# A change to a kernel

A Trainium2 kernel in raw Bass. Each change is traced through the code before it is run; then its result is given, and at the end why.

## The inputs

From the reference program:

~~~python
kernel_name = 'mk_flamingo_gated_d1_seqx_r4_2bcc33'
~~~

The reference program's inputs, by name, type and shape:

~~~text
x: float32 [8, 256, 512]
ctx_2048: float32 [8, 256, 512]
mask_Bx1x2048_fk1: float32 [8, 1, 512]
g_xattn: float32 [1]
g_ffn: float32 [1]
L0_xattn_Wq: float32 [256, 256]
L0_xattn_bq: float32 [256]
L0_xattn_Wk: float32 [256, 256]
L0_xattn_bk: float32 [256]
L0_xattn_Wv: float32 [256, 256]
L0_xattn_bv: float32 [256]
L0_ffn_Wr: float32 [32, 512]
L0_ffn_U: float32 [32, 512, 16]
L0_ffn_V: float32 [32, 16, 512]
L0_ffn_attr: float32 [32, 32]
L0_ffn_Wa: float32 [1, 32]
~~~

## The kernel

This version passes the check below. Parts that the changes do not touch are left out, as marked.

~~~python
import concourse.bass as bass
from concourse import mybir
from contextlib import ExitStack
F32 = mybir.dt.float32
F32R = mybir.dt.float32r
ALU = mybir.AluOpType
ACT = mybir.ActivationFunctionType
AX_X = mybir.AxisListType.X
B, C, T = 8, 256, 512
D = 16
HG = 4
NG = 4
NT = T // 128
NC = C // 128
# ... lines 15 to 36 left out
def build(nc, x, ctx_, mask, mask_cols, mask_quads, g_x, g_f, wqT, wkT, wvT, bq, bk, bv, wu, v2, attr, wa, out):
    with ExitStack() as st_:
# ... lines 39 to 50 left out
        wq_lo, wq_hi = sb("wq_lo", [128, NC, C], F32R), sb("wq_hi", [128, NC, C], F32R)
# ... lines 52 to 75 left out
        xn_hi, xn_lo = sb("xn_hi", [128, NC, T], F32R), sb("xn_lo", [128, NC, T], F32R)
# ... lines 77 to 146 left out
        def parts_of(b, ct, hi, lo, place):
            if isinstance(b, int) and b == 0 and ct == 1:
                return first_second_half[place:place + 2]
# ... lines 150 to 158 left out
        max_banks = st_.enter_context(nc.psum_tensor("max_banks", [128, 3, 512], F32))
        max_bank = [max_banks[:, i] for i in range(3)]
        exp_banks = st_.enter_context(nc.psum_tensor("exp_banks", [128, 2, 512], F32))
        pv_bank = bank("pv_bank")
        pair_banks = st_.enter_context(nc.psum_tensor("pair_banks", [128, 2, 512], F32))
        bankA, bankB = pair_banks[:, 0], pair_banks[:, 1]
# ... lines 165 to 192 left out
        q_proj, k_proj, v_proj = sem("q_proj"), sem("k_proj"), sem("v_proj")
# ... lines 194 to 201 left out
        xn_done, xn_hi_done, ctx_hi_done, h_done = (
            sem(n) for n in ("xn_done", "xn_hi_done", "ctx_hi_done", "h_done"))
        q_biased, k_biased, q_hi_done, k_hi_done = (
            sem(n) for n in ("q_biased", "k_biased", "q_hi_done", "k_hi_done"))
# ... lines 206 to 228 left out
        def wait_apart(eng, place, *waits):
            for s, value in waits:
                wait(eng, s, value)
            eng.memset(carrier[0:1, place:place + 1], 0.0)
# ... lines 233 to 239 left out
        def max_bank_of(g, u):
            return max_bank[MAX_BANKS[g * UNITS + u]]
# ... lines 242 to 473 left out
        def _(pool):
# ... lines 475 to 502 left out
            def low_xn(b, ct):
                pool.wait_ge(xn_hi_done, b * 2 + (ct + 1))
                low_part(pool, xn_lo[:, ct], x_sb[:, ct], xn_hi[:, ct], xn_split)
# ... lines 506 to 594 left out
            def mask_q(b, ct):
                pool.wait_ge(q_biased, b * 2 + (ct + 1))
# ... lines 597 to 739 left out
        def _(act):
# ... lines 741 to 750 left out
            def high_xn(b, ct):
                act.wait_ge(xn_done, b * 2 + (ct + 1))
                wait(act, q_proj, b * 2)
                act.activation(xn_hi[:, ct], x_sb[:, ct], ACT.Copy).then_inc(xn_hi_done, 1)
# ... lines 755 to 762 left out
            def bias_q(b, ct, bank=bankB):
# ... lines 764 to 768 left out
                act.activation(qf[:], bank[:], ACT.Identity, bias=bq_sb[:, ct:ct + 1], scale=0.25)\
                   .then_inc(q_biased, 1)
# ... lines 771 to 819 left out
            high_weights(q_consts, 32, wq_sb, wq_hi[:], wq_hi_done)
            bias_k(0, 0, bankA)
# ... lines 822 to 831 left out
            bias_k(0, 1, bankA)
# ... lines 833 to 841 left out
            act.activation(first_max_T[:], bankA[0:2 * UNITS, 0:128], ACT.Copy).then_inc(first_max_copied, 1)
# ... lines 843 to 848 left out
            def body(b, first, last, inputs_left):
                hW, hX, hY = b * 2 - 2, b * 2 - 1, b * 2
                for n in range(SLOTS):
                    g, s = divmod(n, NT)
                    if n == 2 and first:
                        bias_q(b + 1, 0, bankA)
# ... lines 855 to 860 left out
                    if n == 7 and not last:
                        bias_q(b + 1, 1, bankA)
# ... lines 863 to 875 left out
                    if n == 14 and inputs_left:
                        bias_q(b + 2, 0, bankA)
# ... lines 878 to 925 left out
            act.activation(zT[:], bankA[:], ACT.Copy).then_inc(zT_copied, 1)
            exp_scores(B * 2 - 1)
        @block.vector
        def _(dve):
# ... lines 930 to 998 left out
            def split_hT(h):
                dve.wait_ge(hT_hi_done, h + 1)
                dve.tensor_tensor(hT_lo[:], bankA[:], hT_hi[:].bitcast(F32), ALU.subtract).then_inc(hT_split, 1)
# ... lines 1002 to 1050 left out
            low_part(dve, xn_lo[:, 0], x_sb[:, 0], xn_hi[:, 0], xn_split)
# ... lines 1052 to 1054 left out
            low_part(dve, xn_lo[:, 1], x_sb[:, 1], xn_hi[:, 1], xn_split)
            dve.wait_ge(wq_hi_done, 1)
            low_part(dve, wq_lo[:], wq_sb, wq_hi[:], wq_split)
# ... lines 1058 to 1062 left out
            dve.wait_ge(q_biased, 1)
# ... lines 1064 to 1174 left out
            def last_hT(h):
                dve.wait_ge(h_T, h + 1)
                dve.wait_ge(ffn_in, h)
                dve.tensor_copy(hT_hi[:], bankA[:]).then_inc(hT_hi_done, 1)
                split_hT(h)
            def last_scores(h):
                dve.wait_ge(ffn_in, h + 1)
                dve.wait_ge(z_done, h)
                dve.tensor_copy(hU[:, PAD:PAD + E_], max_bank[0][:, 0:E_]).then_inc(hU_done, 1)
# ... lines 1184 to 1190 left out
            def last_z(h):
# ... lines 1192 to 1194 left out
                for bank, start, s0, s1 in ((max_bank[0], E_, 0, E_FIRST), (max_bank[1], 0, E_FIRST, E_)):
                    count = s1 - s0
                    dve.tensor_tensor(z[:, s0 * R:s1 * R].rearrange("p (s r) -> p s r", r=R),
                                      bank[:, start:start + count * R].rearrange("p (s r) -> p s r", r=R),
                                      gs[:, s0:s1].unsqueeze(2).to_broadcast([128, count, R]), ALU.mult)\
                       .then_inc(z_done, 1)
            def last_zT(h):
                dve.wait_ge(z_T, h + 1)
                dve.wait_ge(ffn_out, h)
                dve.tensor_copy(zT_hi[:], bankA[:]).then_inc(zT_hi_done, 1)
                dve.wait_ge(zT_hi_done, h + 1)
                dve.tensor_tensor(zT_lo[:], bankA[:], zT_hi[:].bitcast(F32), ALU.subtract).then_inc(zT_split, 1)
# ... lines 1207 to 1237 left out
        def _(pe):
            released = {"A": (z_done, 0), "B": (z_done, 0)}
            banks = {"A": bankA, "B": bankB}
# ... lines 1241 to 1269 left out
            def tiles(parts, count, cols=slice(None)):
                return [[t[:, c, cols] for c in range(count)] for t in parts]
            def column_tiles(parts):
                return [[t[:, k * 128:(k + 1) * 128] for k in range(NT)] for t in parts]
            def project_q(b, ct, name="B"):
                pe.wait_ge(xn_split, b * 2 + 2)
                take(name, q_biased, b * 2 + (ct + 1))
                product(banks[name][:], tiles((wq_hi, wq_lo), NC, slice(ct * 128, (ct + 1) * 128)),
                        tiles((xn_hi, xn_lo), NC), q_proj)
            def project_k(b, ct, name="B"):
                pe.wait_ge(ctx_split, b * 2 + 2)
                take(name, k_biased, b * 2 + (ct + 1))
                product((bankA if name == "A" else bankB)[:], tiles((wk_hi, wk_lo), NC, slice(ct * 128, (ct + 1) * 128)),
# ... lines 1283 to 1289 left out
            def project_qk(b, ct, phase):
                if phase == 0:
                    pe.wait_ge(xn_split, b * 2 + 2)
                    pe.wait_ge(ctx_split, b * 2 + 2)
                    take_pair((q_biased, b * 2 + ct + 1), (k_biased, b * 2 + ct + 1))
                cols = slice(ct * 128, (ct + 1) * 128)
                sides = (((wq_hi, wq_lo), (xn_hi, xn_lo)), ((wk_hi, wk_lo), (ctx_hi, ctx_lo)))
                terms = [(lambda i, rows, c=c, a=a: sides[i][0][a][rows, c, cols], lambda i, rows, c=c, r=r: sides[i][1][r][rows, c])
                         for c in range(NC) for a, r in ((0, 0), (0, 1), (1, 0))]
                row_tiles(phase, (bankA, bankB), terms, qk_half, b * 2 + ct - 1, (q_proj, k_proj))
# ... lines 1300 to 1325 left out
                    wait(pe, max_done, (b * NG + g) * UNITS + (v + 1 - max_bank_age(g, v)))
                    rows = slice(e * 64, e * 64 + K_MAX)
                    pe.matmul(max_bank_of(g, v)[:], qa[rows, g, p, tt * 128:(tt + 1) * 128], ka[rows, g, p],
                              start=True, stop=True).then_inc(max_logits, 1)
            def exp_pair(b, g, s, p, last):
                if s == 0 and p == 0:
                    pe.wait_ge(max_loaded[g], b * 32 + (32 if g else 64))
                n = g * NT + s
                pair = ((b * NG + g) * NT + s) * PAIRS + p
                if isinstance(b, int) and b == 0 and n == 0 and p == 0:
                    pe.wait_ge(v_biased_done, 2)
                if two_pairs(n - 1, last):
                    pe.wait_ge(exp_done, pair - 1)
                elif p and two_pairs(n, last):
                    pe.wait_ge(max_done, B * NG * UNITS)
                else:
                    wait(pe, exp_done, pair)
                banks = logit_banks(n, p, last)
                for e in range(2):
                    rows = slice(e * 64, e * 64 + K_EXP)
                    pe.matmul(banks[:, e], ka[rows, g, p, s * 128:(s + 1) * 128], qa[rows, g, p],
                              start=True, stop=True).then_inc(exp_logits, 1)
            def probs_v(b, g, s):
                G = b * NG + g
                pe.wait_ge(exp_done, (G * NT + s + 1) * PAIRS)
                if s == 0:
                    pe.wait_ge(v_ready, G + 1)
                    wait(pe, pv_T, G)
                for j in range(HG):
                    mm = pe.matmul(pv_bank[32 * j:32 * j + 32], v_ext[:, g, s, j], probs[:, s % 2, j],
                                   start=(s == 0), stop=(s == NT - 1), skip_group_check=True)
                mm.then_inc(pv_step, 1)
            def transpose4(dst, tiles, done):
                for k in range(NT):
                    mm = pe.transpose(dst[:, k * 128:(k + 1) * 128], tiles(k), ident[:])
                mm.then_inc(done, 1)
            def turn_rows(src, start, done):
                pe.matmul(pair_banks[:, 0, start:start + 64], wq_hi[0:64, 0, 0:128], wq_hi[0:64, 0, 0:64], start=True, stop=True)
                for k in range(NT):
                    for r in range(2):
                        rows = slice(r * 64, r * 64 + 64)
                        mm = pe.transpose(pair_banks[:, r, start + k * 64:start + (k + 1) * 64],
                                          src[rows, k * 128:(k + 1) * 128], ident[rows, rows])
                mm.then_inc(done, 1)
            def transpose_h(h):
                pe.wait_ge(h_done, h + 1)
                take_pair((hT_copied, h + 1))
                turn_rows(h_sb, 0, h_T)
            def transpose_z(h):
                pe.wait_ge(z_done, h + 1)
                take_pair((zT_copied, h + 1))
                turn_rows(z, HALF, z_T)
            def ffn_first(h, phase):
                if phase == 0:
                    pe.wait_ge(hT_split, h + 1)
                    pe.wait_ge(wu_split, NT)
                    take_pair((hU_done, h + 1))
                terms = [(lambda i, rows, k=k, a=a: a[rows, k * 128:(k + 1) * 128],
                          lambda i, rows, k=k, r=r: r[rows, k, i * FHALF:(i + 1) * FHALF])
                         for k in range(NT) for a, r in ((hT_hi, wu_hi), (hT_hi, wu_lo), (hT_lo, wu_hi))]
                row_tiles(phase, (bankA[:, 0:FHALF], bankB[:, 0:FHALF]), terms, ffn_first_half, h + 1, (ffn_in, None))
            def ffn_second(h, phase):
                if phase == 0:
                    pe.wait_ge(zT_split, h + 1)
                    pe.wait_ge(v2_split, NT)
                    take_pair((y_done, h + 1))
                terms = [(lambda i, rows, k=k, a=a: a[rows, k * 128:(k + 1) * 128],
                          lambda i, rows, k=k, r=r: r[rows, k, i * HALF:(i + 1) * HALF])
                         for k in range(NT) for a, r in ((zT_hi, v2_hi), (zT_hi, v2_lo), (zT_lo, v2_hi))]
                row_tiles(phase, (bankA[:, 0:HALF], bankB[:, 0:HALF]), terms, ffn_second_half, h + 1, (ffn_out, None))
            def low_last_product(dst, lhs, rhs, low_ready, done):
                (lhs_hi, lhs_lo), (rhs_hi, rhs_lo) = lhs, rhs
                count = len(lhs_hi)
                for k in range(count):
                    pe.matmul(dst, lhs_hi[k], rhs_hi[k], start=(k == 0), stop=False)
                    pe.matmul(dst, lhs_hi[k], rhs_lo[k], start=False, stop=False)
                pe.wait_ge(*low_ready)
                for k in range(count):
                    mm = pe.matmul(dst, lhs_lo[k], rhs_hi[k], start=False, stop=(k == count - 1))
                mm.then_inc(done, 1)
# ... lines 1406 to 1414 stand in the diff
                take("B", q_biased, 1)
                for n, (c, w, r) in enumerate(steps):
                    if n == 0:
                        pe.wait_ge(wq_hi_done, 1)
                    if n in (0, 2):
                        pe.wait_ge(xn_split, c + 1)
                    if n == 4:
                        pe.wait_ge(wq_split, 1)
                    mm = pe.matmul(bankB[:], w[:, c, 0:128], r[:, c], start=(n == 0), stop=(n == len(steps) - 1))
                mm.then_inc(q_proj, 1)
            pe.wait_ge(wk_split, 1)
            project_k(0, 0, "A")
            project_first_q()
            project_k(0, 1, "A")
            project_q(0, 1)
            pe.wait_ge(wv_split, 1)
            project_first_v(0)
            project_first_v(1)
            for m in range(PAIR_UNITS):
                max_pair(0, 0, m)
            pe.wait_ge(ident_ready, 7)
            pe.wait_ge(max_parts, 1)
            take("A", first_max_copied, 1)
            pe.transpose(bankA[0:2 * UNITS, 0:128], neg_max_parts[:].bitcast(F32), ident[:]).then_inc(first_max_turned, 1)
            for m in range(EARLY):
                max_pair(0, 1, m)
            pe.wait_ge(padded, 2)
            def body(b, first, last, inputs_left):
                hV, hW, hX, hY = b * 2 - 3, b * 2 - 2, b * 2 - 1, b * 2
                second = isinstance(b, int) and b == 1
                if first:
                    pair_free[:] = [(first_max_copied, 1), (q_biased, 2)]
                elif second:
                    pair_free[:] = [(hT_copied, 1)]
                else:
                    pair_free[:] = [(y_done, hV + 1)]
                for n in range(SLOTS):
                    g, s = divmod(n, NT)
                    maxima(b, n, 0, first, last)
                    exp_pair(b, g, s, 0, last)
                    if two_pairs(n, last):
                        exp_pair(b, g, s, 1, last)
                    if s or g or not first:
                        probs_v(*((b, g) if s else before(b, g)), (s - 1) % NT)
                    if n == 7 and not (first or last):
                        transpose_z(hW)
                    if n == 14 and not (first or last):
                        transpose_z(hX)
                    if not two_pairs(n, last):
                        maxima(b, n, 1, first, last)
                        exp_pair(b, g, s, 1, last)
                        maxima(b, n, 2, first, last)
                    if n in (0, 1) and first:
                        project_qk(b + 1, 0, n)
                    if n == 0 and not (first or second):
                        ffn_second(hV, 1)
                    if n in (1, 2) and not first:
                        ffn_first(hW, n - 1)
                    if n in (3, 4) and not last:
                        project_v(b + 1, n - 3)
                    if n in (5, 6) and not last:
                        project_qk(b + 1, 1, n - 5)
                    if n == 7 and not (first or last):
                        transpose_h(hX)
                    if n == 4 and last:
                        transpose_h(hX)
                    if n == 5 and last:
# ... lines 1482 to 1487 stand in the diff
                        ffn_second(hW, n - 8)
                    if n in (10, 11) and not (first or last):
                        ffn_first(hX, n - 10)
                    if n == 11 and last:
                        transpose_z(hX)
                    if n in (12, 13) and last:
                        ffn_first(hY, n - 12)
                    if n in (12, 13) and inputs_left:
                        project_qk(b + 2, 0, n - 12)
                    if n == 10 and last:
                        transpose_h(hY)
                    if n == 14 and not last:
                        transpose_h(hY)
                    if n in (14, 15) and last:
                        ffn_second(hX, n - 14)
                    if n == 15 and not (first or last):
                        ffn_second(hX, 0)
            batches(pe, body)
            h = B * 2 - 1
            probs_v(B - 1, NG - 1, NT - 1)
# ... lines 1508 to 1520 stand in the diff
            pe.wait_ge(zT_hi_done, h)
            z_hi, z_lo = column_tiles((zT_hi, zT_lo))
            terms = [(z_hi[k], v) for k in range(NT) for v in (v2_hi[:, k], v2_lo[:, k])]
            low_terms = [(z_lo[k], v2_hi[:, k]) for k in range(NT)]
            for n, (a, r) in enumerate(terms[:4]):
                pe.matmul(bankB, a, r, start=(n == 0), stop=False)
            pe.wait_ge(hT_hi_done, h + 1)
            for n in range(2):
                low_last_product(max_bank[n][:, 0:FHALF], column_tiles((hT_hi, hT_lo)),
                             tiles((wu_hi, wu_lo), NT, slice(n * FHALF, (n + 1) * FHALF)), (hT_split, h + 1), ffn_in)
            for a, r in terms[4:]:
                pe.matmul(bankB, a, r, start=False, stop=False)
            pe.wait_ge(zT_split, h)
            for n, (a, r) in enumerate(low_terms):
                mm = pe.matmul(bankB, a, r, start=False, stop=(n == NT - 1))
            mm.then_inc(ffn_out, 1)
            pe.wait_ge(z_done, h + 2)
            pe.wait_ge(hT_split, h + 1)
            transpose4(bankA, lambda k: z[:, k * 128:(k + 1) * 128], z_T)
            pe.wait_ge(zT_hi_done, h + 1)
            pe.wait_ge(exp_done, SLOTS * B * PAIRS)
            for n in range(2):
                low_last_product(exp_banks[:, n, 0:HALF], column_tiles((zT_hi, zT_lo)),
                             tiles((v2_hi, v2_lo), NT, slice(n * HALF, (n + 1) * HALF)), (zT_split, h + 1), ffn_out)
def kernel(**inputs):
    import numpy as np
    import concourse.bacc as bacc
    from concourse.bass_utils import run_bass_kernel_spmd
    a = {k: np.asarray(v) for k, v in inputs.items()}
    def column_tiles(v):
        return v.reshape(-1, 128).T
    def by_channel(v):
        return v.reshape(v.shape[:-1] + (NC, 128 // D, D)).swapaxes(-1, -2).reshape(v.shape)
    named = {
        "x": a["x"].reshape(B * C, T),
        "ctx": a["ctx_2048"].reshape(B * C, T),
        "mask": a["mask_Bx1x2048_fk1"],
        "mask_cols": column_tiles(a["mask_Bx1x2048_fk1"].reshape(-1)),
        "mask_quads": np.tile(a["mask_Bx1x2048_fk1"].reshape(-1, 32).T, (4, 1)),
        "g_x": a["g_xattn"],
        "g_f": a["g_ffn"],
        "wqT": by_channel(a["L0_xattn_Wq"].T),
        "wkT": by_channel(a["L0_xattn_Wk"].T),
        "wvT": a["L0_xattn_Wv"].T,
        "bq": column_tiles(by_channel(a["L0_xattn_bq"])),
        "bk": column_tiles(by_channel(a["L0_xattn_bk"])),
        "bv": a["L0_xattn_bv"],
        "wu": np.concatenate([a["L0_ffn_Wr"].T, a["L0_ffn_U"].transpose(1, 0, 2).reshape(T, E_ * R)], axis=1),
        "v2": a["L0_ffn_V"].reshape(E_ * R, T),
        "attr": a["L0_ffn_attr"],
        "wa": a["L0_ffn_Wa"],
    }
    nc = bacc.Bacc("TRN2", target_bir_lowering=False, num_devices=1)
    arrays, aps = {}, []
    for name, v in named.items():
        v = np.ascontiguousarray(v)
        arrays["in_" + name] = v
        aps.append(nc.dram_tensor("in_" + name, v.shape, mybir.dt.from_np(v.dtype), kind="ExternalInput").ap())
    out = nc.dram_tensor("out_0", (B * C, T), F32, kind="ExternalOutput").ap()
    build(nc, *aps, out)
    r = run_bass_kernel_spmd(nc, [arrays], core_ids=[0])
    return r.results[0]["out_0"].reshape(B, C, T)
~~~

## The check

Each version is built for the chip and then run in the instruction-level simulator with its race detector on. The run must end, and the outputs must be finite and agree with the reference within bounds. A version can fail by a data race, a semaphore race, a deadlock, NaN or inf, wrong values, a read of memory that it has not written, or a refusal by the build. The simulator fills memory that was never written with NaN and refuses most reads of bytes that still belong to an earlier tile.

## Change 1, to the kernel above

~~~diff
--- before.py
+++ after.py
@@ -1406,9 +1406,9 @@
             def maxima(b, n, i, first, last):
                 for mb, mg, m in max_share(b, n, i, first, last):
                     max_pair(mb, mg, m)
-            def keep_running(count):
+            def keep_running(count, place):
                 for n in range(count):
-                    pe.matmul(max_bank[2], wq_hi[:, 0, 0:128], xn_hi[:, 0], start=True, stop=True)
+                    pe.matmul(place, wq_hi[:, 0, 0:128], wq_hi[:].rearrange("p c o -> p (c o)"), start=True, stop=True)
             def project_first_q():
                 steps = [(c, w, r) for c in range(NC) for w, r in ((wq_hi, xn_hi), (wq_hi, xn_lo))]
                 steps += [(c, wq_lo, xn_hi) for c in range(NC)]
@@ -1482,6 +1482,9 @@
                         transpose_z(hW)
                     if n in (6, 7) and last:
                         ffn_first(hX, n - 6)
+                    if n in (8, 9, 10, 11) and first:
+                        pe.wait_ge(q_biased, 4)
+                        keep_running(4, bankA)
                     if n in (8, 9) and not (first or last):
                         ffn_second(hW, n - 8)
                     if n in (8, 9) and last:
@@ -1508,13 +1511,13 @@
             pe.wait_ge(z_done, h)
             pe.wait_ge(y_done, h - 1)
             transpose4(bankA, lambda k: z[:, k * 128:(k + 1) * 128], z_T)
-            keep_running(3)
+            keep_running(3, max_bank[2])
             pe.wait_ge(pv_summed, B * NG)
-            keep_running(8)
+            keep_running(8, max_bank[2])
             pe.wait_ge(xp_done, h + 1)
-            keep_running(3)
+            keep_running(3, max_bank[2])
             pe.wait_ge(stats2_done, h + 1)
-            keep_running(4)
+            keep_running(4, max_bank[2])
             pe.wait_ge(h_done, h + 1)
             pe.wait_ge(zT_copied, h)
             transpose4(bankA, lambda k: h_sb[:, k * 128:(k + 1) * 128], h_T)
~~~

### Trace

1. The diff, hunk by hunk.
 - Hunk 1: `keep_running(count)` becomes `keep_running(count, place)`. The target was `max_bank[2]` and is now `place`. The moving operand was `xn_hi[:, 0]` and is now all of `wq_hi`, viewed as `p (c o)`. The stationary operand stays `wq_hi[:, 0, 0:128]`.
 - Hunk 2: in the PE body, for n = 8..11 with `first`, `pe.wait_ge(q_biased, 4)` and four matmuls into `bankA` are added.
 - Hunk 3: four tail calls pass `max_bank[2]` explicitly.

2. Operand shapes and legality. `wq_hi` is `[128, NC, C]` = [128, 2, 256] in F32R, so the flattened view is [128, 512] with unit step. The old operand `xn_hi[:, 0]` was [128, T] = [128, 512], also F32R. The stationary operand is [128, 128] and gives 128 output partitions. `bankA = pair_banks[:, 0]` and `max_banks[:, 2]` are each [128, 512] F32, which is 2048 bytes, exactly one bank. The Trainium skill's PSUM page limits one matmul output to one bank, and this fits. Both operands are in SBUF and have equal dtypes. `bankA` without `[:]` is an AP, just as `bankB` is passed in the tail.

3. Is all of `wq_hi` written before the read? `high_weights(q_consts, 32, wq_sb, wq_hi[:], wq_hi_done)` covers the whole tensor. PE executes `pe.wait_ge(wq_hi_done, 1)` inside `project_first_q`, ahead of the body. The same function already reads `w[:, c, 0:128]` with c = 0 and 1, and `project_q(0, 1)` reads columns 128..255. The new moving operand therefore reads bytes PE has already used behind that wait. No printed line writes `wq_hi` later, and `project_qk` needs it intact for every batch. The tail now reads `wq_hi` instead of `xn_hi`, which leaves one dependency fewer.

4. Values of `q_biased`. Each `bias_q` adds 1. Batch 0 gives 1 and 2, and the body's `pair_free[:] = [(first_max_copied, 1), (q_biased, 2)]` agrees. ACT then runs `bias_q(b + 1, 0, bankA)` at n = 2, giving 3, and `bias_q(b + 1, 1, bankA)` at n = 7, giving 4. The next is `bias_q(b + 2, 0, bankA)` at n = 14, giving 5. All come from one ACT queue in order, so 4 names exactly the read of `bankA` for batch 1, ct 1. `mask_q` and `take_pair` use the same numbering. Waits at 9, 10 and 11 repeat a value already met.

5. Can the new wait hang PE at n = 8? The fourth `bias_q` needs `q_proj` from `project_qk(b + 1, 1, ...)`, issued at n = 5 and 6. In slot 8 PE has already passed `exp_pair(b, g, s, 1, last)`. There pair = (2·4 + 0)·2 + 1 = 17, so `wait(pe, exp_done, 17)` was met, and that means 17 pairs exponentiated. Sixteen are slots 0..7 and the seventeenth is slot 8's first pair. The ACT exp lines are left out. If slot 8's exponent is issued in ACT iteration 8, the `bias_q` of iteration 7 is ahead of it on the same queue, and the new wait finds nothing left to wait for.

6. Suppose instead that ACT issues exponents a slot early. Could the bias then depend on later PE work? Its visible input is `q_proj`, from slot 6. It also rewrites `qf`, which Pool's `mask_q(1, 0)` must have consumed. The printed wait of that mask is on `q_biased` 3, which ACT gives at n = 2, ahead of the bias at n = 7. The remaining ACT and Pool waits are left out. No printed wait points from this bias to PE slot 8 or later, so no cycle shows.

7. Who else may hold `bankA` in slots 8..11 of batch 0? The PE users, in order:
 - n = 0, 1: `project_qk(1, 0)`, read by ACT at slot 2.
 - n = 3, 4: `project_v(1, ...)`, whose bank lines are left out.
 - n = 5, 6: `project_qk(1, 1)`, read by ACT at slot 7.
 At phase 0 the n = 5 call executes `take_pair(...)`, which takes both banks, so any earlier pair reader was finished before that write. `row_tiles(phase, (bankA, bankB), ..., (q_proj, k_proj))` puts q in `bankA` and k in `bankB`. The only reader left after slot 6 is therefore `bias_q(1, 1, bankA)`, whose completion is the value 4. The k reader may still be busy, but it reads `bankB`, another bank.

8. Do other slot 8..11 branches put live data there? `ffn_second(hW, n - 8)` and `ffn_first(hX, n - 10)` carry `not (first or last)`, and the others carry `last`. For `first` nothing live occupies `bankA`. Later batches never take the new branch.

9. First new write against ACT: PE waits on a semaphore attached to the activation itself, so the read is complete. The matmuls carry no increment, so could a later reader of `bankA` overlap them? The next user is `project_qk(b + 2, 0, n - 12)` at n = 12, 13, read by ACT after a `q_proj` increment. The Trainium skill's tensor engine page states that matmuls start and complete in program order, so that increment also covers the sixteen filler matmuls of slots 8..11. If `inputs_left` were false, `transpose_h(hY)` at n = 14 would come next, under the same ordering.

10. Row tiles. The PSUM page warns that TensorE writes from different row tiles into one bank can collide. The filler uses all 128 rows, and the next `bankA` writer is a 64-row tile in slot 12. A full-height matmul shares row groups with every half tile, so the two are not independent tiles running side by side. Between them stand slot 12's `exp_pair` matmuls and `probs_v`, the latter also full height. The previous half-tile writes of slots 5 and 6 are separated by the `q_biased` wait. This suspicion ends without a failure, though it rests on how full and half tiles overlap, which the skill does not spell out.

11. Accumulation bits. The filler has `start=True, stop=True`, so it clears and then sets the bits of `bankA` only. No group is open there: `project_qk(1, 1)` closed in slot 6. The next group accumulates over `terms` in `row_tiles`, whose body is left out. It already had to start over a bank full of set bits left by slot 6, and the filler leaves the same state: every column set. Nothing accumulates onto filler data unless it would already have accumulated onto old q data. `pv_bank`, whose group stays open across slots, is another bank.

12. `pair_free` is not touched by the filler. At n = 12 `take_pair` waits for the values recorded at n = 5, `q_biased` 4 and `k_biased` 4. From the filler to slot 12's half tiles, PE-to-PE reuse needs only queue order, so no release is missing.

13. Tail. All four printed calls now carry two arguments, so no arity error arises there. Target, counts and position are unchanged. Reading `wq_hi` in place of `xn_hi` adds no writer conflict, by step 3.

14. Weighing. The riskiest new access is the slot 8 write of `bankA` while ACT may still read q for batch 1, ct 1. The line `pe.wait_ge(q_biased, 4)` closes it exactly, and by step 5 it most likely costs no wait. The leftover uncertainty is the row-tile treatment and the omitted ACT and `project_v` lines. The forecast is a pass.

Verdict before the run: it passes the check (chance of passing: 90 in 100).

### Result

The version passed the check.

## Why change 1 passed

A near version failed with a data race:

~~~text
RaceCondition: Single-core race (core 0)
WRITE(xn_hi) without proper synchronization with prior op READ(xn_hi) which is PE instruction #317, but this WRITE is only synchronized with PE instructions through #313.
Prior Instruction I-4722 :  PE Matmult out=[dt.float32@pair_banks_set:[[1024, 128], [1, 512]]] in=[dt.float32r@xn_hi_set:[[1024, 128], [1, 512]], dt.float32r@wq_hi_set:[[512, 128], [1, 128]]] start_tensor_calc=True stop_tensor_calc=True tile_size=(128, 128) tile_position=(0, 0) 
[cut]
~~~

From that version to this one:

~~~diff
--- before.py
+++ after.py
@@ -1409,5 +1409,5 @@
             def keep_running(count, place):
                 for n in range(count):
-                    pe.matmul(place, wq_hi[:, 0, 0:128], xn_hi[:, 0], start=True, stop=True)
+                    pe.matmul(place, wq_hi[:, 0, 0:128], wq_hi[:].rearrange("p c o -> p (c o)"), start=True, stop=True)
             def project_first_q():
                 steps = [(c, w, r) for c in range(NC) for w, r in ((wq_hi, xn_hi), (wq_hi, xn_lo))]
~~~

The easiest place to break is the moving operand of the filler. `high_xn` on ACT waits for its input on `xn_done`, and its own wait against PE reads of `xn_hi` is `wait(act, q_proj, b * 2)`. For batch 2 that is 4, the count reached by `project_qk(1, 1, …)` in slots 5 and 6 of batch 0. The new `keep_running(4, bankA)` calls run in slots 8 to 11, after that increment, and carry no `then_inc`. A filler that reads `xn_hi[:, 0]` is therefore a read the ACT wait does not cover.

The near version did exactly this. Its message names a PE matmul into `pair_banks` with `xn_hi` moving and a [128, 128] `wq_hi` stationary, instruction #317, while the write was synchronized only through #313. The writer is not printed in full; it is likely the `act.activation(xn_hi[:, ct], …)` of batch 2.

The passing line reads `wq_hi[:].rearrange("p c o -> p (c o)")`. That buffer is filled once, behind `wq_hi_done`, and no printed line rewrites it. The rule comes from the code and the message: a wait on an increment attached to an earlier matmul does not cover later reads.

The write of `bankA` is held by `pe.wait_ge(q_biased, 4)`.

The trace in hindsight. The forecast was right. Step 3 decided it by finding no later printed writer of `wq_hi`, and steps 4 and 7 closed the bank. The trace noted "one dependency fewer" but never followed `high_xn` against a filler reading `xn_hi`, and step 14 ranked `bankA` as riskiest. Steps 5, 6, 7, 10, 11 and 12 rested in part on left-out ACT, Pool, `project_v`, `row_tiles` or `take_pair` lines; step 6's account of the mask order was a guess. The pass settles that the added wait causes no hang in the simulator and that its race detector accepts the `bankA` reuse. Row-tile overlap on the chip stays open.

To carry over. When filler matmuls without an increment are added to a loop, check each operand they read against the waits that the next writer's engine has passed: if those count only earlier matmuls' increments, the read is not covered, and the filler should read a buffer that is not rewritten, or the writer should wait for an increment of the filler or of a later matmul.
